# A change to a kernel

A Trainium2 kernel in raw Bass. Each change is traced through the code before it is run; then its result is given, and at the end why.

## The inputs

From the reference program:

~~~python
kernel_name = 'mk_vit_tower_d1_tok_img768_r4_5d4c5c'
~~~

The reference program's inputs, by name, type and shape:

~~~text
x: float32 [16, 3, 112, 112]
L0_tok_conv1_w: float32 [64, 3, 3, 3]
L0_tok_conv1_b: float32 [64]
L0_tok_gn1_g: float32 [64]
L0_tok_gn1_b: float32 [64]
L0_tok_rconv1_w: float32 [64, 64, 3, 3]
L0_tok_rconv1_b: float32 [64]
L0_tok_gn2_g: float32 [64]
L0_tok_gn2_b: float32 [64]
L0_tok_rconv2_w: float32 [64, 64, 3, 3]
L0_tok_rconv2_b: float32 [64]
L0_tok_proj_w: float32 [192, 64, 16, 16]
L0_tok_proj_b: float32 [192]
L0_tok_row_emb: float32 [256, 192]
L0_tok_col_emb: float32 [256, 192]
L0_attn_Wqkv: float32 [192, 576]
L0_attn_bqkv: float32 [576]
L0_attn_Wproj: float32 [192, 192]
L0_attn_bproj: float32 [192]
L0_ffn_gumbel_weights: float32 [3]
L0_ffn_n1l_g: float32 [192]
L0_ffn_n1l_b: float32 [192]
L0_ffn_n1s_g: float32 [192]
L0_ffn_n1s_b: float32 [192]
L0_ffn_w_qkv: float32 [192, 576]
L0_ffn_w_proj: float32 [192, 192]
L0_ffn_b_proj: float32 [192]
L0_ffn_n2l_g: float32 [192]
L0_ffn_n2l_b: float32 [192]
L0_ffn_n2s_g: float32 [192]
L0_ffn_n2s_b: float32 [192]
L0_ffn_w_fc1: float32 [192, 768]
L0_ffn_b_fc1: float32 [768]
L0_ffn_w_fc2: float32 [768, 192]
L0_ffn_b_fc2: float32 [192]
~~~

## The kernel

This version passes the check below. Parts that the changes do not touch are left out, as marked.

~~~python
import concourse.bass as bass
from concourse import mybir
from contextlib import ExitStack
import numpy as np
F32, F16 = mybir.dt.float32, mybir.dt.float16
ALU, ACT = mybir.AluOpType, mybir.ActivationFunctionType
B, C, P, CH, E = 16, 3, 16, 64, 192
HP = 7
ROWS = B * HP
NPAT = ROWS * HP
SL, WD = 9, 18
PAD = SL * WD
HALF = 8 * P
U = 8
Q = 4
UNITS = NPAT // U
GU = 14
GROUPS = UNITS // GU
G = GU * U
FU = E // U
RUN = (U - 1) * PAD + 8 * WD + P
PLANE = (NPAT + 2 * U + 1) * PAD
# ... lines 23 to 25 left out
TR = 55
DENSE = SL * P
NCH = 6
CHN = [22, 22, 21, 21, 21, 21]
CHS = [sum(CHN[:c]) for c in range(NCH)]
WCH = max(CHN)
W1_READY = W_READY = 9
class Chain:
    def __init__(self, eng, sem, base):
        self.eng, self.sem, self.at = eng, sem, base
    def did(self, ins):
        ins.then_inc(self.sem, 1)
# ... lines 38 to 44 stand in the diff
        def sb(name, shape, dt=F32):
            return ctx.enter_context(nc.sbuf_tensor("sb_" + name, shape, dt))
        def sem(name):
            return ctx.enter_context(nc.semaphore(name))
        whi = sb("whi", [128, HALF, E], F16)
        wlo = sb("wlo", [128, 2, WCH, E], F16)
        arena = sb("arena", [128, 2, 2 * G * HALF], F16)
        g2 = arena[:, :, :].rearrange("p b (h g n) -> p b h g n", h=2, g=G)
        f32q = sb("f32q", [128, U * DENSE])
        g1f = f32q[:, 0:U * HALF].rearrange("p (g n) -> p g n", g=U)
        ghl = [sb(f"ghl_{i}", [128, 2, U * PAD], F16) for i in range(2)]
        g2f = sb("g2f", [128, U, HALF])
# ... lines 57 to 67 left out
        gsc = [sb(f"gsc_{s}", [128, w]) for s, w in enumerate(wide)]
        gsh = [sb(f"gsh_{s}", [128, w]) for s, w in enumerate(wide)]
        wid = sb("wid", [128, 2, 3, U])
        eps = sb("eps", [128, 2, U])
# ... lines 72 to 77 stand in the diff
        xhl = b0[0:ROWS, n:n + 12 * 7 * PAD].rearrange("p (q n) -> p q n", q=12)
        n += 12 * 7 * PAD
        fws = b0[:, n:n + 1536].rearrange("p (h t m) -> p h t m", h=2, t=6)
        n += 1536
        tws = b0[:, n:n + 2 * TR].rearrange("p (h m) -> p h m", h=2)
        n += 2 * TR
# ... lines 84 to 86 left out
        wlst = b1[:, 0:HALF * E].rearrange("p (n e) -> p n e", n=HALF)
        stage = [f32q[:, :], b1[:, HALF * E:HALF * E + 2 * U * DENSE].bitcast(F32)]
        wv = wlo[0:TR, :, :, :].rearrange("p a b c -> p (a b c)").bitcast(F32)
        tev = [wv[:, i * U * DENSE:(i + 1) * U * DENSE].rearrange("p (e n) -> p e n", e=U) for i in range(2)]
        wst = whi[:, 0:24, :].rearrange("p a c -> p (a c)").bitcast(F32)
        rst32, fst32 = wst[:, 0:768], wst[:, 768:1536]
        tst32, w1st32 = wst[:, 1536:1536 + TR], wst[0:KC, 1600:1728]
# ... lines 94 to 101 left out
        s_wld, s_xld, s_wprep, s_w1s = sem("weights_loaded"), sem("x_loaded"), sem("weights_prepared"), sem("w1_placed")
        s_cst, s_xvar, s_xstd, s_xz, s_xhl, s_xch = (sem("constants"), sem("x_var"), sem("x_std"), sem("x_zeroed"),
                                               sem("x_split"), sem("x_chain"))
        s_scr, s_zero, s_padz = sem("x_stored"), sem("zero_tile"), sem("pads_zeroed")
        s_wid = sem("parameters_widened")
        s_pld = [sem(f"proj_loaded{i}") for i in range(2)]
        s_psp, s_fold, s_tps = sem("proj_split"), sem("fold_done"), sem("t_done")
        s_whi, s_wlo, s_tev = sem("w_hi"), sem("w_lo_done"), sem("t_evacuated")
        s_ts = [sem(f"t_stored{i}") for i in range(2)]
        s_wst = sem("w_lo_stored")
        s_wch = [sem(f"w_chunk{i}") for i in range(2)]
        s_im = [sem(f"im_loaded{i}") for i in range(2)]
        s_c1, s_rc = sem("conv1_done"), sem("rconv_done")
        s_ms, s_st, s_rd = ([sem(f"{n}{s}") for s in (1, 2)] for n in ("moments", "group_means", "means_read"))
        s_dch, s_pch, s_sh = ([sem(f"{n}{s}") for s in (1, 2)] for n in ("dve_chain", "pool_chain", "affine"))
# ... lines 117 to 122 stand in the diff
            with eng.Fori(0, (GROUPS - 1) // 2) as i:
                group(2 * i + 1, 1, False)
                group(2 * i + 2, 0, False)
        def over_units(eng, g, pair, first):
            pair(g * GU, 0, first)
            with eng.Fori(1, GU // 2) as j:
                pair(g * GU + 2 * j, j, False)
        @block.sync
        def _(sp):
# ... lines 132 to 137 left out
            def load_proj(n, p):
                sp.dma_start(stage[p], a["proj"][:, bass.ds(n * (U * DENSE), U * DENSE)]).then_inc(s_pld[p], 16)
# ... lines 140 to 145 left out
            def fold_io(i, p, last):
                n = 2 * i + p
                if not last:
                    sp.wait_ge(s_psp, 2 * n + 2)
                    load_proj(n + 2, p)
                sp.wait_ge(s_tev, 3 * n + 3)
                sp.dma_start(bass.AP(tensor=ts.tensor, offset=n * (U * TR * DENSE),
                                     ap=[[DENSE, TR], [TR * DENSE, U], [1, DENSE]]),
                             tev[p][:, :, :]).then_inc(s_ts[p], 16)
            with sp.Fori(0, 3) as i:
                for p in range(2):
                    fold_io(i, p, False)
            sp.wait_ge(s_xch, 42)
            for c in range(C):
                sp.dma_start(xs.rearrange("(r w) (c n) -> r c w n", w=7, c=C)[:, c], xt[:, c]).then_inc(s_scr, 16)
            sp.wait_ge(s_xhl, 13)
            for h in range(2):
                sp.dma_start(bass.AP(tensor=scr, offset=h * 6 * PLANE, ap=[[7 * PAD, ROWS], [PLANE, 6], [1, 7 * PAD]]),
                             xhl[:, 6 * h:6 * h + 6, :]).then_inc(s_scr, 16)
            sp.wait_ge(s_zero, 1)
# ... lines 166 to 180 stand in the diff
                                 bass.AP(tensor=scr, offset=u * (U * PAD) + kx,
                                         ap=[[PLANE, 12], [WD, 2], [1, RUN]])).then_inc(s_im[p], 16)
# ... lines 183 to 188 stand in the diff
                             wlod.ap()[:, CHS[c] * E:(CHS[c] + CHN[c]) * E]).then_inc(s_wch[c % 2], 16)
            def group(g, b, first):
                if not first:
                    sp.wait_ge(s_wst, 16)
                for j in range(GU // 2):
                    for p in range(2):
                        u = g * GU + 2 * j + p
                        sp.wait_ge(s_c1, 2 * u + 3)
                        load_im(u + 2, p)
                    if not first and j < NCH:
                        load_chunk(g, j)
# ... lines 200 to 215 stand in the diff
            gp.memset(half_neg[:, :], -0.5).then_inc(s_cst, 1)
            gp.memset(half_pos[:, :], 0.5).then_inc(s_cst, 1)
            gp.memset(eps[:, 0, :], 0.0).then_inc(s_cst, 1)
            gp.memset(eps[:, 1, :], EPS * WS * WS).then_inc(s_cst, 1)
# ... lines 220 to 255 left out
        def _(act):
            def fold_step(i, p, first):
# ... lines 258 to 263 left out
                if not first:
                    act.wait_ge(s_ts[p], 16 * i)
# ... lines 266 to 303 left out
            act.sem_inc(s_g2, 4)
# ... lines 305 to 310 left out
        def _(pe):
# ... lines 312 to 328 left out
            def fold_step(i, p, first):
                n = 2 * i + p
                pe.wait_ge(s_psp, 2 * n + 2)
                for q in range(2):
                    if not first:
                        pe.wait_ge(s_wlo, 2 * (n - 2) + q + 1)
# ... lines 335 to 349 left out
            def conv1(q, p):
                v = im[p][:, :].rearrange("p (g r w) -> p g r w", g=U, r=SL)
                nc.tensor.matmul(c1[q][:, :], w1s[:, :], v[:, q * Q:q * Q + Q, 0:8, 0:P], start=True, stop=True)
                nc.tensor.matmul(c1[q][0:CH, :].rearrange("p (g n) -> p g n", g=Q)[:, :, 0:P], w1s[:, 0:CH],
                                 v[:, q * Q:q * Q + Q, 8, 0:P], start=True, stop=True).then_inc(s_c1, 1)
# ... lines 355 to 367 left out
            def chunk_waits(g, c):
# ... lines 369 to 371 left out
                pe.wait_ge(s_wch[c % 2], 16 * ((NCH // 2) * (g - 1) + c // 2 + 1))
            def emit(u, q, p, g, b, first, im_count, s_idx=None):
# ... lines 374 to 378 left out
                if s_idx is not None and s_idx >= 4:
# ... lines 380 to 382 left out
                    lo, hi = (CHS[c] + (CHN[c] * (part + x)) // 4 for x in range(2))
# ... lines 384 to 387 left out
                if last is not None and part == 3:
                    last.then_inc(s_pj if c == NCH - 1 else s_pc, 1)
                    if c == NCH - 1:
                        pe.sem_inc(s_pc, 1)
# ... lines 392 to 412 left out
            pe.sem_inc(s_c1, 1)
            pe.sem_inc(s_pc, 2)
            pe.sem_inc(s_pj, 1)
            pe.wait_ge(s_w1s, 32)
            pe.wait_ge(s_im[0], 96)
            pe.wait_ge(s_tev, 3 * FU)
            pe.wait_ge(s_wlo, 2 * FU)
# ... lines 420 to 428 left out
            for c in range(NCH):
                chunk_waits(GROUPS, c)
                last = run(project(0, CHS[c], CHS[c] + CHN[c]))
                last.then_inc(s_pj if c == NCH - 1 else s_pc, 1)
        @block.vector
        def _(dve):
# ... lines 435 to 438 left out
            v.tensor_tensor(tst32[:, TR - 1:TR], par[:, 0:1], par[:, 6:7], ALU.add).then_inc(s_wprep, 1)
            dve.wait_ge(s_wprep, 1)
            n = 1
            for src, dst in ((rst32, rws), (fst32, fws), (tst32, tws), (w1st32, w1hl)):
                hi, lo = (dst[:, k].rearrange("p a b -> p (a b)") if len(dst.shape) == 4 else dst[:, k, :] for k in range(2))
                v.tensor_scalar(hi, src, WS, None, ALU.mult).then_inc(s_wprep, 1)
                dve.wait_ge(s_wprep, n + 1)
                v.scalar_tensor_tensor(lo, src, WS, hi, ALU.mult, ALU.subtract).then_inc(s_wprep, 1)
                n += 2
            assert n == W1_READY == W_READY
            def proj_split(i, p, first):
# ... lines 450 to 453 left out
                hi, lo = (ghl[p][:, h, :].rearrange("p (r w) -> p r w", w=WD)[:, :, 1:17] for h in range(2))
                src = stage[p].rearrange("p (r w) -> p r w", w=P)
                v.tensor_scalar(hi, src, WS, None, ALU.mult).then_inc(s_psp, 1)
                dve.wait_ge(s_psp, 2 * n + 1)
                v.scalar_tensor_tensor(lo, src, WS, hi, ALU.mult, ALU.subtract).then_inc(s_psp, 1)
            def w_lo(i, p):
                n = 2 * i + p
                for q in range(2):
                    dve.wait_ge(s_whi, 2 * n + q + 1)
                    sl = bass.ds(n * U + q * Q, Q)
                    v.scalar_tensor_tensor(wlst[:, :, sl].rearrange("p n e -> p e n"),
                                           rc[p][q][:, :].rearrange("p (e n) -> p e n", e=Q), 1.0 / WS,
                                           whi[:, :, sl].rearrange("p n e -> p e n"), ALU.mult,
                                           ALU.subtract).then_inc(s_wlo, 1)
# ... lines 468 to 486 left out
            v.tensor_scalar(xsd[:, 2, :], xsd[:, 1, :], 1e-6, float(P) ** 0.5, ALU.add, ALU.mult).then_inc(s_xvar, 1)
# ... lines 488 to 496 left out
            for q in range(6):
                c, pr = q // 2, q % 2
                src = xt[:, c].rearrange("p w (r k j) -> p w r k j", k=2, j=P)[:, :, :, pr, :]
                dst = [xhl[:, 6 * h + q, :].rearrange("p (w r j) -> p w r j", w=7, r=SL)[:, :, 1:9, 1:17]
                       for h in range(2)]
                v.tensor_copy(dst[0], src).then_inc(s_xhl, 1)
                dve.wait_ge(s_xhl, 2 * q + 2)
                v.tensor_tensor(dst[1], src, dst[0], ALU.subtract).then_inc(s_xhl, 1)
# ... lines 505 to 520 left out
            dve.wait_ge(s_tps, FU)
            dve.wait_ge(s_padz, 3)
            dve.wait_ge(s_scr, 16 * 8)
            v.sem_inc(s_rd[0], 1)
            v.sem_inc(s_rd[1], 1)
            v.sem_inc(s_pjr, 1)
            v.sem_inc(s_sp2, 2)
            def channel_stats(stage_, s, n0, src, at):
                for m in range(Q):
                    v.bn_stats(bn6[s][:, at + m, :], src[:, m * HALF:(m + 1) * HALF]).then_inc(s_dch[stage_], 1)
            def moments(stage_, s, n0):
# ... lines 532 to 538 left out
                v.scalar_tensor_tensor(ms[s][:, 1, :, :], b6[:, :, :, 2], 2.0 / HALF, ms[s][:, 1, :, :], ALU.mult,
                                       ALU.add).then_inc(s_ms[stage_], 1)
            def read_means(stage_, s, n):
                dve.wait_ge(s_st[stage_], n + 1)
                v.tensor_tensor(mst[s][:, :, :], st[:, 0:2 * wide[s]].rearrange("p (a b) -> p a b", a=2),
                                eps[:, :, 0:wide[s]], ALU.add).then_inc(s_rd[stage_], 1)
            def split1(k, q, p):
                dve.wait_ge(s_g1, k + 1)
                src = g1f[:, q * Q:q * Q + Q, :].rearrange("p g (r w) -> p g r w", w=P)
                hi, lo = (ghl[p][:, h, :].rearrange("p (g r w) -> p g r w", g=U, r=SL)[:, q * Q:q * Q + Q, :, 1:17]
# ... lines 549 to 555 left out
                for half, to, at in parts:
                    ins = v.tensor_tensor(lo[half, :, to, :], src[half, :, at, :], hi[half, :, to, :], ALU.subtract)
                ins.then_inc(s_sp1, 1)
            def split2(k, q, buf, slot):
                dve.wait_ge(s_g2, k + 5)
                src = g2f[:, q * Q:q * Q + Q, :]
                hi, lo = (g2[:, buf, h, bass.ds(slot, Q), :] for h in range(2))
                v.tensor_copy(hi, src).then_inc(s_sp2h, 1)
                dve.wait_ge(s_sp2h, k + 1)
                v.tensor_tensor(lo, src, hi, ALU.subtract).then_inc(s_sp2, 1)
            def group(g, b, first):
# ... lines 567 to 588 left out
                def pair(u0, j, first, head):
                    for p in range(2):
                        for q in range(2):
                            if head and p == 1 and q == 1:
                                dve.wait_ge(s_pj, g if not first else 1)
                            slot(u0 + p, q, p, j, head, first)
                pair(g * GU, 0, first, True)
                with dve.Fori(1, GU // 2) as j:
                    pair(g * GU + 2 * j, j, False, False)
            def tokens(g):
                dve.wait_ge(s_pj, g + 2)
                dve.wait_ge(s_emb, 16 * g + 16)
# ... lines 601 to 611 left out
            dve.wait_ge(s_wst, 16)
            with dve.Fori(0, (GROUPS - 1) // 2) as i:
                group(2 * i + 1, 1, False)
                tokens(2 * i)
                group(2 * i + 2, 0, False)
                tokens(2 * i + 1)
            K = 2 * UNITS
            dve.wait_ge(s_rc, K)
            channel_stats(1, N2[1], None, rc[1][1], Q)
            moments(1, N2[1], 10 * (UNITS - 1) + 8)
# ... lines 622 to 627 stand in the diff
NH, HS = 12, 16
HID = 4 * E
HC = E // 2
# ... lines 631 to 637 stand in the diff
        def sem(name):
            return ctx.enter_context(nc.semaphore("t_" + name))
        ident = sb("ident", [128, 128])
        ones = sb("ones", [1, 128])
        khalf = sb("khalf", [128, NT])
# ... lines 643 to 652 stand in the diff
        mrow = sb("mrow", [1, E])
        pjb = sb("pjb", [1, E])
        embt = sb("embt", [128, NT, E])
        xst = sb("xst", [128, NT, C * P * P])
        xsT = [sb(f"xsT{i}", [128, 6, 128]) for i in range(2)]
        h = sb("h", [128, NT, E])
        xn = sb("xn", [128, NT, E])
        x2 = xst[:, :, 0:E]
# ... lines 661 to 664 left out
        xT = sb("xT", [HC, 2, NTOK])
        qkT = big[0:HC, 6144:6144 + 4 * NTOK].rearrange("p (m n) -> p m n", m=4)
        vt = big[:, 10240:10240 + 2 * NT * E].rearrange("p (i j n) -> p i j n", j=HT, n=2 * HS)
        kb = [sb(f"kb{i}", [HC, 2, 2, HT, TI]) for i in range(2)]
# ... lines 669 to 674 left out
        yT = sb("yT", [HC, 2, 128])
        wqkv = [sb(f"wqkv{i}", [HC, 2, 3 * E]) for i in range(2)]
        wpr = [sb(f"wpr{i}", [HC, 2, E]) for i in range(3)]
        qb = sb("qb", [HC, 4])
        vb = sb("vb", [1, E])
        lnp = sb("lnp", [HC, 2, 8])
        w1 = sb("w1", [HC, 2, HID])
        b1 = sb("b1", [128, 6])
        w2 = sb("w2", [128, 6, E])
        w2v = sb("w2v", [128, 3, 6, E])
# ... lines 685 to 700 stand in the diff
        y_p, y_c, yt_p, yt_c, o_p, o_c = (sem("y_psum"), sem("y_done"), sem("yT_psum"), sem("yT_copied"),
                                          sem("o_psum"), sem("o_added"))
        h_p, h_c, m_p, m_c = sem("hid_psum"), sem("hid_gelu"), sem("mlp_psum"), sem("mlp_added")
        block = ctx.enter_context(nc.Block())
# ... lines 705 to 723 stand in the diff
            ld(wpr[1][:, :, :], a["wproj2"].rearrange("(k p) n -> p k n", k=2))
            ld(qb[:, :], a["qkb"])
            ld(vb[:, :], a["vb"])
            ld(lnp[:, :, :], a["lnp"])
            ld(w1[:, :, :], a["w1"].rearrange("(k p) n -> p k n", k=2))
# ... lines 729 to 752 stand in the diff
                nc.gpsimd.tensor_tensor(rs[:, t:t + 1], ve[:, t:t + 1], khalf[:, 0:1], ALU.pow).then_inc(ln_r[n], 1)
            def kblocks(at, t):
                n = at * NT + t
                pool.wait_ge(qk_c, 8 * at + 8)
                if n >= 2:
                    pool.wait_ge(sc_p, n - 1)
                for i in range(2):
                    for k in range(2):
                        src = qkT[:, 2 + k, t * 128 + 64 * i:t * 128 + 64 * i + TI]
                        ins = nc.gpsimd.tensor_tensor(
                            kb[n % 2][:, i, k, :, :], src.unsqueeze(1).broadcast_to((HC, HT, TI)),
                            hmask[:, :].unsqueeze(2).broadcast_to((HC, HT, TI)), ALU.mult)
                ins.then_inc(kb_r, 1)
# ... lines 766 to 776 stand in the diff
                        rstd(2, t - 2)
        @block.scalar
        def _(act):
            act.wait_ge(d_w, 16 * NW)
            def copy(dst, src, done, **kw):
                nc.scalar.activation(dst, src, ACT.Identity if kw else ACT.Copy, **kw).then_inc(done, 1)
            for k in range(3):
                act.wait_ge(wrt_p, k + 1)
                for j in range(2):
                    copy(wrT[:, 2 * k + j, :], bank[k][:, j * E:(j + 1) * E], wrt_c)
            for t in range(NT):
                for k in range(2):
                    act.wait_ge(xt_p, 2 * t + k + 1)
                    n = (4, 2)[k]
# ... lines 791 to 796 stand in the diff
                    for k in range(2):
                        kw = {}
                        if g is not None:
                            c = g + (0 if t < NT // 2 else 2)
                            kw = dict(scale=lnp[:, k, c:c + 1], bias=lnp[:, k, c + 1:c + 2])
                        copy(xT[:, k, t * 128:(t + 1) * 128], bank[t % 4][0:HC, k * 128:(k + 1) * 128], ln_tc, **kw)
            def attention(at):
                for m in range(4):
                    for hf in range(2):
# ... lines 806 to 808 left out
                        copy(qkT[:, m, 512 * hf:512 * hf + 512], bank[4 + n % 4][0:HC, :], qk_c, **kw)
                for i in range(NT):
                    act.wait_ge(v_p, NT * at + i + 1)
                    src = bank[i % 4][:, 0:2 * E].rearrange("p (a j n) -> p a j n", a=2, j=HT)
                    copy(vt[0:64, 2 * i:2 * i + 2, :, 0:HS], src[0:64, :, :, 0:HS], v_c)
                    for k in range(2):
                        copy(vt[64:128, 2 * i + k, :, HS:2 * HS], src[64:128, 1 - k, :, HS:2 * HS], v_c)
                def exp(t):
                    n = at * NT + t
                    act.wait_ge(sc_r, n + 1)
                    nc.scalar.activation(pr[n % 2][:, :, 0:TI], pr[n % 2][:, :, 0:TI], ACT.Exp).then_inc(ex, 1)
                exp(0)
                exp(1)
                for t in range(NT + 1):
                    n = at * NT + t
                    if t < NT:
                        for k in range(2):
                            act.wait_ge(pt_p, 2 * n + k + 1)
                            m = (4, 2)[k]
                            copy(pT[:, 4 * k:4 * k + m, :], bank[4 + k][:, 0:m * 128].rearrange("p (a b) -> p a b", a=m), pt_c)
                    if t >= 1:
                        act.wait_ge(yt_p, n)
                        copy(yT[:, :, :], bank[7][0:HC, 0:256].rearrange("p (a b) -> p a b", a=2), yt_c)
                    if t + 2 < NT:
                        exp(t + 2)
            act.wait_ge(vz, 1)
# ... lines 835 to 840 left out
            for v in range(4):
                for j in range(6):
# ... lines 843 to 845 left out
                    nc.scalar.activation(hid[v % 2][:, j, :], bank[n % 4][:, :], ACT.Gelu, bias=b1[:, j:j + 1],
                                         scale=1.0).then_inc(h_c, 1)
                    n += 1
        @block.tensor
# ... lines 850 to 856 stand in the diff
                        last = nc.tensor.transpose(bank[k][:, j * E + e * HC:j * E + (e + 1) * HC],
# ... lines 858 to 868 stand in the diff
                    for j in range((4, 2)[k]):
                        m = 4 * k + j
# ... lines 871 to 877 stand in the diff
                    xt(t + 1)
                pe.wait_ge(xt_c, 2 * t + 2)
                if t >= 4:
                    pe.wait_ge(tk_c, t - 3)
                o = bank[4 + t % 4][:, 0:E]
                mm(o, ones[:, :], brow[:, 0, :], start=True, stop=False)
                for m in range(6):
                    last = mm(o, xsT[t % 2][:, m, :], wrT[:, m, :], start=False, stop=(m == 5))
                last.then_inc(tk_p, 1)
            def transposed(n, m):
                for t in range(NT):
# ... lines 889 to 891 left out
                    for k in range(2):
                        last = nc.tensor.transpose(bank[t % 4][0:HC, k * 128:(k + 1) * 128],
                                                   xn[:, t, k * HC:(k + 1) * HC], ident[:, :])
                    last.then_inc(ln_tp, 1)
            def attention(at, n_tc):
# ... lines 897 to 939 left out
                for t in range(NT + 1):
# ... lines 941 to 949 left out
                    if t >= 1:
# ... lines 951 to 953 left out
                        for k in range(2):
                            last = nc.tensor.transpose(bank[7][0:HC, k * 128:(k + 1) * 128], y[:, k * HC:(k + 1) * HC],
                                                       ident[:, :])
# ... lines 957 to 959 left out
                    if t < NT:
                        for j in range(HT):
                            if j % 4 == 0:
                                pe.wait_ge(pt_c, 2 * n + j // 4 + 1)
                            for i in range(2):
                                last = mm(bank[6][64 * i:64 * i + 64, j * 2 * HS:(j + 1) * 2 * HS],
                                          pT[:, j, 64 * i:64 * i + 64], vt[:, 2 * t + i, j, :], start=True, stop=True)
                        last.then_inc(y_p, 1)
                    if t >= 1:
                        pe.wait_ge(yt_c, n)
                        small = at == 1 and t - 1 >= NT // 2
                        wp = wpr[at + small]
                        o = bank[7][:, 256:256 + E]
                        mm(o, ones[:, :], brow[:, 1 + at + small, :], start=True, stop=False)
# ... lines 974 to 982 stand in the diff
            keep = (E, E, E // 2, E // 3)
            def hidden(v):
                for j in range(6):
# ... lines 986 to 988 left out
                    ks = [(k, min(HC, keep[v] - HC * k)) for k in range(2) if keep[v] > HC * k]
                    for x, (k, c) in enumerate(ks):
                        last = mm(bank[n % 4][:, :], w1[0:c, k, j * 128:(j + 1) * 128],
                                  xT[0:c, k, 512 * (v > 0):512 * (v > 0) + 512], start=(x == 0), stop=(x == len(ks) - 1))
                    last.then_inc(h_p, 1)
            def second(v):
                pe.wait_ge(h_c, 6 * v + 6)
                w = keep[v]
                for t in range(4):
                    o = bank[4 + t]
                    if v == 1:
                        pe.wait_ge(m_c, t + 1)
                    if v <= 1:
                        mm(o[:, 0:E], ones[:, :], brow2[:, v, :], start=True, stop=False, skip_group_check=True)
# ... lines 1003 to 1013 left out
        def _(dve):
            v = nc.vector
            count = [0]
            def link(ins):
                count[0] += 1
                ins.then_inc(dch, 1)
                dve.wait_ge(dch, count[0])
            def variance(n, t, x):
                link(v.bn_stats(st6[:, t, :], x[:, t, :]))
                link(v.bn_aggr(mv[:, t, :], st6[:, t, :]))
                v.tensor_scalar(ve[:, t:t + 1], mv[:, t, 1:2], EPS, None, ALU.add).then_inc(ln_v[n], 1)
            def normed(n, t, x, dst):
# ... lines 1026 to 1047 stand in the diff
            for i, c in enumerate((E, E // 2, E // 3)):
                link(v.tensor_scalar(mrow[:, 0:c], mrow[:, 0:c], gw[0:1, i:i + 1], None, ALU.add))
            link(v.tensor_tensor(brow[:, 3, :], brow[:, 2, :], mrow[:, :], ALU.mult))
            link(v.tensor_tensor(brow2[:, 1, :], brow2[:, 0, :], mrow[:, :], ALU.mult))
            link(v.tensor_scalar(wpr[2][:, :, :], wpr[1][:, :, :], gw[0:HC, 0:1], None, ALU.mult))
# ... lines 1053 to 1073 stand in the diff
                    dve.wait_ge(sc_p, n + 1)
                    if n >= 2:
                        dve.wait_ge(pt_p, 2 * (n - 1))
                    p, m = pr[n % 2], mx[n % 2]
                    src = [bank[2 * (n % 2) + k][:, 0:HT * TI].rearrange("p (a b) -> p a b", a=HT) for k in range(2)]
                    heads = [slice(HT * k, HT * k + HT) for k in range(2)]
                    if at == 0:
                        for k in range(2):
                            ins = v.tensor_tensor(p[:, heads[k], 0:TI], src[k],
                                                  causal[:, :].unsqueeze(1).broadcast_to((128, HT, TI)), ALU.add)
                        link(ins)
                        src = [p[:, heads[k], 0:TI] for k in range(2)]
                    for k in range(2):
                        ins = v.tensor_reduce(m[:, heads[k]], src[k], AX.X, ALU.max)
                    link(ins)
                    for k in range(2):
                        ins = v.tensor_tensor(p[:, heads[k], 0:TI], src[k],
                                              m[:, heads[k]].unsqueeze(2).broadcast_to((128, HT, TI)), ALU.subtract)
# ... lines 1092 to 1094 left out
                for t in range(NT + 1):
                    n = at * NT + t
                    if t < NT:
                        dve.wait_ge(ex, n + 1)
                        link(v.tensor_reduce(sm[n % 2][:, :], pr[n % 2][:, :, 0:TI], AX.X, ALU.add))
# ... lines 1100 to 1103 left out
                    if t < NT:
                        dve.wait_ge(y_p, n + 1)
                        dve.wait_ge(dch, count[0])
                        v.tensor_tensor(y[:, :].rearrange("p (a b) -> p a b", a=NH),
                                        bank[6][:, 0:E].rearrange("p (a b) -> p a b", a=NH),
                                        ri[n % 2][:, :].unsqueeze(2).broadcast_to((128, NH, HS)), ALU.mult).then_inc(y_c, 1)
                    if t >= 1:
                        dve.wait_ge(o_p, n)
                        v.tensor_tensor(x[:, t - 1, :], x[:, t - 1, :], bank[7][:, 256:256 + E], ALU.add).then_inc(o_c, 1)
                        dve.wait_ge(o_c, n)
                        norms(at, t - 1)
            def norms(at, t):
                if at == 0:
                    if t < NT:
                        variance(1, t, h)
                    if 1 <= t <= NT:
                        normed(1, t - 1, h, x2)
                        dve.wait_ge(ln_x[1], t)
                        variance(2, t - 1, x2)
                    if t >= 2:
                        normed(2, t - 2, x2, xn)
                else:
                    if t < NT:
                        variance(3, t, x2)
                    if 1 <= t <= NT:
                        normed(3, t - 1, x2, xn)
                        ins = v.tensor_tensor(h[:, t - 1, :], h[:, t - 1, :], x2[:, t - 1, :], ALU.add)
                        if t == NT:
                            link(ins)
# ... lines 1133 to 1137 left out
            for half in range(2):
                for t in range(4):
                    dve.wait_ge(m_p, t + 1 if half == 0 else 12 + t + 1)
                    n = 4 * half + t
                    v.tensor_tensor(h[:, n, :], h[:, n, :], bank[4 + t][:, 0:E], ALU.add).then_inc(m_c, 1)
def build_program(nc, a, out):
# ... lines 1144 to 1151 stand in the diff
    o["x"] = inp["x"].reshape(B, C, HP, P, HP, P).transpose(1, 0, 2, 4, 3, 5).reshape(C, ROWS, HP, P * P)
    names = ("conv1_b", "gn1_g", "gn1_b", "rconv1_b", "gn2_g", "gn2_b", "rconv2_b")
    o["params"] = np.stack([np.concatenate([tokp[n], tokp[n]]) for n in names], 1)
    r1 = tokp["rconv1_w"].transpose(1, 2, 3, 0)
    r2 = tokp["rconv2_w"].transpose(0, 2, 3, 1)
    rb, fb = np.zeros((2, CH, 2, 3, 2, CH), r1.dtype), np.zeros((2, CH, 2, 3, 2, CH), r1.dtype)
    for slot, hin, hout, ky in ((0, 0, 1, 0), (0, 1, 0, 0), (0, 1, 1, 1), (1, 0, 0, 1), (1, 0, 1, 2), (1, 1, 0, 2)):
        rb[hin, :, slot, :, hout] = r1[:, ky]
        fb[hin, :, slot, :, hout] = r2[:, 2 - ky, ::-1]
    o["rbands"], o["fbands"] = rb.reshape(128, 768), fb.reshape(128, 768)
    w1 = tokp["conv1_w"]
    tb = np.zeros((2, CH, TR), w1.dtype)
    for half in range(2):
        tb[half, :, 27 * half:27 * half + 27] = w1.reshape(CH, 27)
    o["tband"] = tb.reshape(128, TR)
    wb = np.zeros((KC, 2, CH), w1.dtype)
    for kx in range(3):
        for c in range(C):
            for dy in range(4):
                par, up = dy % 2, dy // 2
                rows = [kx * 24 + (6 * k + 2 * c + par) * 2 + up for k in range(2)] + [KA + kx * 12 + (2 * c + par) * 2 + up]
                for half in range(2):
                    if 0 <= dy - half <= 2:
                        wb[rows, half] = w1[:, c, dy - half, kx]
# ... lines 1176 to 1188 left out
    at = []
# ... lines 1190 to 1193 left out
    pos = np.zeros((2, 64, 2, E), tokp["row_emb"].dtype)
# ... lines 1195 to 1227 left out
~~~

## The check

Each version is built for the chip and then run in the instruction-level simulator with its race detector on. The run must end, and the outputs must be finite and agree with the reference within bounds. A version can fail by a data race, a semaphore race, a deadlock, NaN or inf, wrong values, a read of memory that it has not written, or a refusal by the build. The simulator fills memory that was never written with NaN and refuses most reads of bytes that still belong to an earlier tile.

## Change 1, to the kernel above

~~~diff
--- before.py
+++ after.py
@@ -38,7 +38,7 @@
         self.at = self.at + 1
     def wait(self):
         self.eng.wait_ge(self.sem, self.at)
-def build_front(nc, a, emb, xs, ts):
+def build_front(nc, a, emb, xs, ts, wrd):
     scr = nc.dram_tensor("x_planes", (12, PLANE), F16)
     wlod = nc.dram_tensor("w_lo", (128, HALF * E), F16)
     with ExitStack() as ctx:
@@ -72,6 +72,13 @@
         half_neg = sb("half_neg", [128, U])
         half_pos = sb("half_pos", [128, 21])
         tok = sb("tok", [G, E])
+        COL = TR // C * DENSE
+        b1f = arena[0:E // 2, 1, :].bitcast(F32)
+        tc_ = [b1f[:, i * 2 * COL:(i + 1) * 2 * COL].rearrange("p (e t n) -> p e t n", e=2, n=DENSE) for i in range(2)]
+        n = 4 * COL
+        wr = b1f[:, n:n + 2 * (C * P * P + 1)].rearrange("p (e n) -> p e n", e=2)
+        n += 2 * (C * P * P + 1)
+        tbias = b1f[:, n:n + 2 * DENSE].rearrange("p (e n) -> p e n", e=2)
         b0, b1 = arena[:, 0, :], arena[:, 1, :]
         n = 2 * C * 7 * 256
         xt = b0[0:ROWS, 0:n].bitcast(F32).rearrange("p (c w n) -> p c w n", c=C, w=7)
@@ -117,6 +124,8 @@
         s_g1, s_sp1h, s_sp1 = sem("gelu1_done"), sem("split1_hi"), sem("split1_done")
         s_g2, s_sp2h, s_sp2 = sem("gelu2_done"), sem("split2_hi"), sem("split2_done")
         s_pc, s_pj, s_pjr, s_emb = sem("chunk_used"), sem("projected"), sem("tokens_out"), sem("emb_stored")
+        s_tc, s_tb = [sem(f"fold_colour{i}") for i in range(2)], sem("fold_bias")
+        s_tcd, s_wz, s_wr = sem("colour_summed"), sem("wr_sums"), sem("wr_stored")
         block = ctx.enter_context(nc.Block())
         def over_groups(eng, group):
             group(0, 0, True)
@@ -166,15 +175,6 @@
             for n, k in ((NPAT, U), (NPAT + U, U), (NPAT + 2 * U, 1)):
                 sp.dma_start(bass.AP(tensor=scr, offset=n * PAD, ap=[[PLANE, 12], [1, k * PAD]]),
                              zt[:, 0:k * PAD]).then_inc(s_scr, 16)
-            with sp.Fori(3, FU // 2 - 1) as i:
-                for p in range(2):
-                    fold_io(i, p, False)
-            for p in range(2):
-                fold_io(FU // 2 - 1, p, True)
-            sp.wait_ge(s_wlo, 2 * FU)
-            sp.dma_start(wlod.ap(), b1[:, 0:HALF * E]).then_inc(s_wst, 16)
-            sp.wait_ge(s_scr, 16 * 8)
-            sp.sem_inc(s_emb, 16)
             def load_im(u, p):
                 for kx in range(3):
                     sp.dma_start(im[p][24 * kx:24 * kx + 24, 0:RUN],
@@ -183,6 +183,17 @@
                     sp.dma_start(im[p][KA + 12 * kx:KA + 12 * kx + 12, 0:RUN],
                                  bass.AP(tensor=scr, offset=u * (U * PAD) + kx,
                                          ap=[[PLANE, 6], [WD, 2], [1, RUN]])).then_inc(s_im[p], 16)
+            with sp.Fori(3, FU // 2 - 1) as i:
+                for p in range(2):
+                    fold_io(i, p, False)
+            sp.wait_ge(s_scr, 16 * 8)
+            load_im(0, 0)
+            load_im(1, 1)
+            for p in range(2):
+                fold_io(FU // 2 - 1, p, True)
+            sp.wait_ge(s_wlo, 2 * FU)
+            sp.dma_start(wlod.ap(), b1[:, 0:HALF * E]).then_inc(s_wst, 16)
+            sp.sem_inc(s_emb, 16)
             def load_chunk(g, c):
                 sp.wait_ge(s_pc, (g - 1) * NCH + c + 1)
                 sp.dma_start(wlo[:, c % 2, 0:CHN[c], :].rearrange("p n e -> p (n e)"),
@@ -200,16 +211,32 @@
                 if not first:
                     sp.wait_ge(s_pjr, g + 1)
                     sp.dma_start(emb[bass.ds((g - 1) * G, G), :], tok[:, :]).then_inc(s_emb, 16)
-            load_im(0, 0)
-            load_im(1, 1)
             over_groups(sp, group)
-            for c in range(NCH):
+            def load_colour(c):
+                for e in range(2):
+                    for half in range(2):
+                        n = 27 * half + 9 * c
+                        sp.dma_start(tc_[c % 2][:, e, 9 * half:9 * half + 9, :].rearrange("p t n -> p (t n)"),
+                                     ts[e * (E // 2):(e + 1) * (E // 2), n:n + 9, :].rearrange("e t n -> e (t n)")
+                                     ).then_inc(s_tc[c % 2], 16)
+            sp.wait_ge(s_ts[0], 16 * (FU // 2))
+            sp.wait_ge(s_ts[1], 16 * (FU // 2))
+            load_chunk(GROUPS, 0)
+            load_chunk(GROUPS, 1)
+            for e in range(2):
+                sp.dma_start(tbias[:, e, :], ts[e * (E // 2):(e + 1) * (E // 2), TR - 1, :]).then_inc(s_tb, 16)
+            load_colour(0)
+            load_colour(1)
+            for c in range(2, NCH):
                 load_chunk(GROUPS, c)
+            sp.wait_ge(s_tcd, 1)
+            load_colour(2)
+            sp.wait_ge(s_tcd, C)
+            sp.dma_start(wrd.rearrange("(e p) n -> p e n", e=2), wr).then_inc(s_wr, 16)
             sp.wait_ge(s_pjr, GROUPS + 1)
             sp.dma_start(emb[(GROUPS - 1) * G:NPAT, :], tok[:, :]).then_inc(s_emb, 16)
             sp.wait_ge(s_emb, 16 * GROUPS + 16)
-            sp.wait_ge(s_ts[0], 16 * (FU // 2))
-            sp.wait_ge(s_ts[1], 16 * (FU // 2))
+            sp.wait_ge(s_wr, 16)
         @block.gpsimd
         def _(pool):
             gp = nc.gpsimd
@@ -622,6 +649,30 @@
             read_means(1, N2[1], UNITS - 1)
             for k in (K - 3, K - 2, K - 1):
                 split2(k, k % 2, 0, (2 * GU + k - K) * Q)
+            dve.wait_ge(s_pj, GROUPS)
+            v.memset(wr, 0.0).then_inc(s_wz, 1)
+            n = 1
+            for c in range(C):
+                dve.wait_ge(s_tc[c % 2], 16 * 4 * (c // 2 + 1))
+                for ky in range(3):
+                    for kx in range(3):
+                        for py in range(2):
+                            d = py - ky + 1
+                            half, off = (0, (d + 1) // 2) if d % 2 else (1, d // 2)
+                            lo, hi = max(0, kx - 1), min(P, P + kx - 1)
+                            for e in range(2):
+                                T = tc_[c % 2][:, e].rearrange("p t (s x) -> p t s x", x=P)
+                                o = wr[:, e, c * P * P:(c + 1) * P * P].rearrange("p (r k x) -> p r k x", k=2, x=P)
+                                o = o[:, :, py, lo:hi]
+                                dve.wait_ge(s_wz, max(1, n - 1))
+                                v.tensor_tensor(o, o, T[:, 9 * half + 3 * ky + kx, off:off + 8, lo - kx + 1:hi - kx + 1],
+                                                ALU.add).then_inc(s_wz, 1)
+                                n += 1
+                if c == 0:
+                    dve.wait_ge(s_tb, 32)
+                    v.tensor_reduce(wr[:, :, C * P * P:], tbias[:, :, :].unsqueeze(2), mybir.AxisListType.X, ALU.add)
+                dve.wait_ge(s_wz, n)
+                v.sem_inc(s_tcd, 1)
             tokens(GROUPS - 1)
 NT = 8
 TI = HP * HP
@@ -631,7 +682,7 @@
 HT = NH // 2
 NTOK = NT * 128
 LOWEST = float(np.finfo(np.float32).min)
-def build_tail(nc, a, emb, xs, ts, out):
+def build_tail(nc, a, emb, xs, wrd, out):
     with ExitStack() as ctx:
         def sb(name, shape, dt=F32):
             return ctx.enter_context(nc.sbuf_tensor("tl_" + name, shape, dt))
@@ -643,10 +694,8 @@
         hmask = sb("hmask", [HC, HT])
         causal = sb("causal", [128, TI])
         pos = sb("pos", [128, 2, E])
-        big = sb("big", [128, 2 * TR * 144])
-        tl = big[0:HC, :].rearrange("p (e t n) -> p e t n", e=2, t=TR)
-        wr = sb("wr", [HC, 2, C * P * P])
-        wrb = sb("wrb", [HC, 2])
+        big = sb("big", [128, 10240 + 2 * NT * E])
+        wr = sb("wr", [HC, 2, C * P * P + 1])
         wrT = sb("wrT", [128, 6, E])
         brow = sb("brow", [1, 5, E])
         brow2 = sb("brow2", [1, 2, E])
@@ -685,16 +734,17 @@
         gw = sb("gw", [128, 3])
         hid = [big[:, i * 3072:(i + 1) * 3072].rearrange("p (j n) -> p j n", j=6) for i in range(2)]
         bank = [ctx.enter_context(nc.psum_tensor(f"bank{i}", [128, 512], F32)) for i in range(8)]
-        d_w, d_tl, d_x, d_out = sem("weights"), sem("tl"), sem("tokens"), sem("out")
+        d_w, d_wb, d_tl, d_out = sem("weights"), sem("weights_of_branches"), sem("residual_weights"), sem("out")
+        d_x = [sem(f"tokens{k}") for k in range(NT // 2)]
         zer = sem("zeroed")
         dch, pch = sem("dve_chain"), sem("pool_chain")
         wprep = sem("wprep")
-        wrs, wrt_p, wrt_c = sem("wr_sum"), sem("wrT_psum"), sem("wrT_copied")
+        wrt_p, wrt_c = sem("wrT_psum"), sem("wrT_copied")
         AX = mybir.AxisListType
         xt_p, xt_c, tk_p, tk_c = sem("xT_psum"), sem("xT_copied"), sem("tok_psum"), sem("tok_done")
         ln_v, ln_r, ln_x = ([sem(f"{n}{k}") for k in range(4)] for n in ("ln_var", "ln_rstd", "ln_x"))
         ln_tp, ln_tc = sem("ln_t_psum"), sem("ln_t_copied")
-        vz = sem("values_zeroed")
+        vz, prp = sem("values_zeroed"), sem("gated_weights")
         qk_p, qk_c, v_p, v_c = sem("qk_psum"), sem("qk_copied"), sem("v_psum"), sem("v_copied")
         kb_r, sc_p, sc_r, ex, pt_p, pt_c = (sem("kblocks"), sem("scores"), sem("scores_shifted"), sem("exp"),
                                            sem("pT_psum"), sem("pT_copied"))
@@ -705,19 +755,28 @@
         @block.sync
         def _(sp):
             def ld(dst, src):
-                sp.dma_start(dst, src).then_inc(d_w, 16)
-            for e in range(2):
-                sp.dma_start(tl[:, e], ts[e * HC:(e + 1) * HC]).then_inc(d_tl, 16)
-            sp.wait_ge(zer, 6)
-            for i in range(2):
-                sl = slice(64 * i, 64 * i + TI)
-                sp.dma_start(xst[sl, :, :], xs.rearrange("(t i n) e -> i n t e", i=2, n=TI)[i]).then_inc(d_x, 16)
-                sp.dma_start(embt[sl, :, :], emb.rearrange("(t i n) e -> i n t e", i=2, n=TI)[i]).then_inc(d_x, 16)
+                sp.dma_start(dst, src).then_inc(done, 16)
+            done = d_w
+            sp.dma_start(wr[:, :, :], wrd.rearrange("(e p) n -> p e n", e=2)).then_inc(d_tl, 16)
             ld(ident[:, :], a["ident"])
+            ld(pos[:, :, :], a["pos"])
+            ld(pjb[:, :], a["proj_b"])
+            ld(brow[:, 1:3, :], a["brow"])
+            ld(brow2[:, 0, :], a["b2"])
+            for k in range(NT // 2):
+                for i in range(2):
+                    for dst, src in ((xst, xs), (embt, emb)):
+                        width = src.shape[1]
+                        n = 2 - (k == NT // 2 - 1 and i == 1)
+                        sp.dma_start(dst[64 * i:64 * i + 64, 2 * k:2 * k + n, :],
+                                     bass.AP(tensor=src.tensor, offset=(4 * k + i) * TI * width,
+                                             ap=[[width, 64], [2 * TI * width, n], [1, width]])).then_inc(d_x[k], 16)
+            for dst, src in ((xst, xs), (embt, emb)):
+                sp.dma_start(dst[64:64 + TI, NT - 1, :], src[NPAT - TI:NPAT, :]).then_inc(d_x[NT // 2 - 1], 16)
+                sp.dma_start(dst[64 + TI:128, NT - 1, :], src[0:64 - TI, :]).then_inc(d_x[NT // 2 - 1], 16)
+            done = d_wb
             ld(hmask[:, :], a["hmask"])
             ld(causal[:, :], a["causal"])
-            ld(pos[:, :, :], a["pos"])
-            ld(pjb[:, :], a["proj_b"])
             ld(wqkv[0][:, :, :], a["wqkv1"].rearrange("(k p) n -> p k n", k=2))
             ld(wqkv[1][:, :, :], a["wqkv2"].rearrange("(k p) n -> p k n", k=2))
             ld(wpr[0][:, :, :], a["wproj1"].rearrange("(k p) n -> p k n", k=2))
@@ -729,24 +788,19 @@
             ld(b1[:, :], a["b1"])
             ld(w2[:, :, :], a["w2"].rearrange("(k p) n -> p k n", p=128))
             ld(gw[:, :], a["gw"])
-            ld(brow[:, 1:3, :], a["brow"])
-            ld(brow2[:, 0, :], a["b2"])
             for t in range(NT):
                 sp.wait_ge(m_c, t + 1)
                 for i in range(2):
                     sp.dma_start(out[2 * t + i], h[64 * i:64 * i + TI, t, :]).then_inc(d_out, 16)
             sp.wait_ge(d_out, 16 * 2 * NT)
-        NW = 18
+        NW, NWB = 5, 13
         @block.gpsimd
         def _(pool):
-            nc.gpsimd.memset(xst[:, :, :], 0.0).then_inc(zer, 1)
-            nc.gpsimd.memset(embt[:, :, :], 0.0).then_inc(zer, 1)
             nc.gpsimd.memset(khalf[:, :], -0.5).then_inc(zer, 1)
             nc.gpsimd.memset(ones[:, :], 1.0).then_inc(zer, 1)
             for i in range(2):
                 nc.gpsimd.memset(pr[i][:, :, :], 0.0).then_inc(zer, 1)
-            pool.wait_ge(zer, 6)
-            pool.wait_ge(wrs, 1)
+            pool.wait_ge(zer, 4)
             nc.gpsimd.memset(vt[:, :, :, :], 0.0).then_inc(vz, 1)
             def rstd(n, t):
                 pool.wait_ge(ln_v[n], t + 1)
@@ -766,11 +820,11 @@
             for t in range(NT):
                 rstd(0, t)
             for at in range(2):
-                kblocks(at, 0)
-                kblocks(at, 1)
+                for t in range(3):
+                    kblocks(at, t)
                 for t in range(NT + 2):
-                    if t + 2 < NT:
-                        kblocks(at, t + 2)
+                    if t + 3 < NT:
+                        kblocks(at, t + 3)
                     if 1 <= t <= NT:
                         rstd(1 if at == 0 else 3, t - 1)
                     if at == 0 and t >= 2:
@@ -791,6 +845,7 @@
                     if t >= 2 and k == 0:
                         act.wait_ge(tk_p, t - 1)
                     copy(xsT[t % 2][:, 4 * k:4 * k + n, :], bank[2 * (t % 2) + k][:, 0:n * 128].rearrange("p (a b) -> p a b", b=128), xt_c)
+            act.wait_ge(d_wb, 16 * NWB)
             def transposed(n, g=None):
                 for t in range(NT):
                     act.wait_ge(ln_tp, n * NT + t + 1)
@@ -850,7 +905,8 @@
         def _(pe):
             mm = nc.tensor.matmul
             pe.wait_ge(d_w, 16 * NW)
-            pe.wait_ge(wrs, 1)
+            pe.wait_ge(zer, 4)
+            pe.wait_ge(d_tl, 16)
             for k in range(3):
                 for j in range(2):
                     for e in range(2):
@@ -858,11 +914,13 @@
                                                    wr[:, e, (2 * k + j) * 128:(2 * k + j + 1) * 128], ident[0:HC, 0:HC])
                 last.then_inc(wrt_p, 1)
             for e in range(2):
-                last = nc.tensor.transpose(bank[3][0:1, e * HC:(e + 1) * HC], wrb[:, e:e + 1], ident[0:HC, 0:HC])
+                last = nc.tensor.transpose(bank[3][0:1, e * HC:(e + 1) * HC], wr[:, e, C * P * P:], ident[0:HC, 0:HC])
             last.then_inc(wrt_p, 1)
             pe.wait_ge(wrt_c, 6)
             pe.wait_ge(wprep, 1)
             def xt(t):
+                if t % 2 == 0:
+                    pe.wait_ge(d_x[t // 2], 64 + 64 * (t == NT - 2))
                 for k in range(2):
                     if t >= 2:
                         pe.wait_ge(xt_c, 2 * (t - 2) + k + 1)
@@ -871,7 +929,6 @@
                         last = nc.tensor.transpose(bank[2 * (t % 2) + k][:, j * 128:(j + 1) * 128],
                                                    xst[:, t, m * 128:(m + 1) * 128], ident[:, :])
                     last.then_inc(xt_p, 1)
-            pe.wait_ge(d_x, 64)
             xt(0)
             for t in range(NT):
                 if t + 1 < NT:
@@ -974,9 +1031,11 @@
                         for k in range(2):
                             last = mm(o, yT[:, k, :], wp[:, k, :], start=False, stop=(k == 1))
                         last.then_inc(o_p, 1)
+            pe.wait_ge(d_wb, 16 * NWB)
             transposed(0, 0)
             attention(0, 2 * NT)
             transposed(1, 2)
+            pe.wait_ge(prp, 1)
             attention(1, 4 * NT)
             transposed(2, 3)
             pe.wait_ge(ln_tc, 6 * NT)
@@ -1026,22 +1085,26 @@
                 dve.wait_ge(ln_r[n], t + 1)
                 v.tensor_scalar(dst[:, t, :], x[:, t, :], mv[:, t, 0:1], rs[:, t:t + 1], ALU.subtract,
                                 ALU.mult).then_inc(ln_x[n], 1)
-            link(v.memset(wr[:, :, :], 0.0))
-            dve.wait_ge(d_tl, 32)
-            for e in range(2):
-                T = tl[:, e].rearrange("p t (s x) -> p t s x", x=P)
-                W = wr[:, e, :].rearrange("p (c r k x) -> p c r k x", c=C, k=2, x=P)
-                for ky in range(3):
-                    for kx in range(3):
-                        for py in range(2):
-                            d = py - ky + 1
-                            half, off = (0, (d + 1) // 2) if d % 2 else (1, d // 2)
-                            lo, hi = max(0, kx - 1), min(P, P + kx - 1)
-                            row = 27 * half + 3 * ky + kx
-                            o = W[:, :, :, py, lo:hi]
-                            link(v.tensor_tensor(o, o, T[:, row:row + 19:9, off:off + 8, lo - kx + 1:hi - kx + 1], ALU.add))
-            v.tensor_reduce(wrb[:, :], tl[:, :, TR - 1, :], AX.X, ALU.add).then_inc(wrs, 1)
             dve.wait_ge(d_w, 16 * NW)
+            dve.wait_ge(wrt_p, 4)
+            v.tensor_tensor(brow[:, 0, :], bank[3][0:1, 0:E], pjb[:, :], ALU.add).then_inc(wprep, 1)
+            def token(t):
+                dve.wait_ge(tk_p, t + 1)
+                v.tensor_tensor(h[:, t, :], bank[4 + t % 4][:, 0:E], embt[:, t, :], ALU.add).then_inc(tk_c, 1)
+                dve.wait_ge(tk_c, t + 1)
+                variance(0, t, h)
+                if t >= 1:
+                    normed(0, t - 1, h, xn)
+            dve.wait_ge(zer, 4)
+            for k in range(NT // 2):
+                dve.wait_ge(d_x[k], 64 + 64 * (k == NT // 2 - 1))
+                tiles = embt[:, 2 * k:2 * k + 2, :]
+                for m in range(2):
+                    link(v.tensor_tensor(tiles, tiles, pos[:, m, :].unsqueeze(1).broadcast_to((128, 2, E)), ALU.add))
+                for t in (2 * k, 2 * k + 1):
+                    token(t)
+            normed(0, NT - 1, h, xn)
+            dve.wait_ge(d_wb, 16 * NWB)
             for i in range(3):
                 v.tensor_scalar(w2v[:, i, :, :], w2[:, :, :], gw[:, i:i + 1], None, ALU.mult)
             link(v.memset(mrow[:, :], 0.0))
@@ -1053,21 +1116,7 @@
             for i, c in ((1, HC), (2, E // 3)):
                 link(v.scalar_tensor_tensor(wpr[2][0:c, 0, 0:c], wpr[1][0:c, 0, 0:c], gw[0:c, i:i + 1],
                                             wpr[2][0:c, 0, 0:c], ALU.mult, ALU.add))
-            dve.wait_ge(wrt_p, 4)
-            v.tensor_tensor(brow[:, 0, :], bank[3][0:1, 0:E], pjb[:, :], ALU.add).then_inc(wprep, 1)
-            dve.wait_ge(d_x, 64)
-            dve.wait_ge(zer, 6)
-            for k in range(2):
-                link(v.tensor_tensor(embt[:, :, :], embt[:, :, :], pos[:, k, :].unsqueeze(1).broadcast_to((128, NT, E)),
-                                     ALU.add))
-            for t in range(NT):
-                dve.wait_ge(tk_p, t + 1)
-                v.tensor_tensor(h[:, t, :], bank[4 + t % 4][:, 0:E], embt[:, t, :], ALU.add).then_inc(tk_c, 1)
-                dve.wait_ge(tk_c, t + 1)
-                variance(0, t, h)
-                if t >= 1:
-                    normed(0, t - 1, h, xn)
-            normed(0, NT - 1, h, xn)
+            v.sem_inc(prp, 1)
             def attention(at, x):
                 def soft(t):
                     n = at * NT + t
@@ -1144,8 +1193,9 @@
     emb = nc.dram_tensor("scratch_emb", (NPAT, E), F32).ap()
     xs = nc.dram_tensor("scratch_x", (NPAT, C * P * P), F32).ap()
     ts = nc.dram_tensor("scratch_fold", (E, TR, SL * P), F32).ap()
-    build_front(nc, a, emb, xs, ts)
-    build_tail(nc, a, emb, xs, ts, out)
+    wrd = nc.dram_tensor("scratch_residual", (E, C * P * P + 1), F32).ap()
+    build_front(nc, a, emb, xs, ts, wrd)
+    build_tail(nc, a, emb, xs, wrd, out)
 def layout(inp):
     o = {}
     tokp = {k[7:]: v for k, v in inp.items() if k.startswith("L0_tok_")}
~~~

### Trace

1. Hunks in order.
- `build_front` gains `wrd`; views `tc_`, `wr`, `tbias` are cut from `arena[0:96, 1, :]`; six semaphores are new.
- Front SP: `load_im(0,0)`, `load_im(1,1)` move before the last two `fold_io`; `load_colour`, bias loads, chunk order and the `wrd` store are added.
- Front DVE: memset of `wr`, 108 adds and one reduce before `tokens(GROUPS - 1)`.
- Tail memory: `tl`, `wrb` go, `big` shrinks, `wr` is 769 wide.
- Tail SP: `d_w`/`d_wb` split, `d_x` per tile pair, 64-row loads; Pool's memsets of `xst`, `embt` go.
- Tail Pool: `kblocks` one further ahead; waits on `wrs` and `zer` change.
- Tail ACT/PE/DVE: new waits `d_wb`, `prp`, `d_x[k]`; token work precedes the gated weights.

2. Space of the views, in fp32. A half of `arena` is 2*112*128 = 28672 fp16 = 14336 fp32. COL = 18*144 = 2592; two `tc_` take 10368, `wr` 1538 reaches 11906, `tbias` 288 reaches 12194. It fits, with no overlap among the views.

3. Does the last group still need `arena` half 1? GROUPS = 7; groups 1, 3, 5 use half 1, group 6 uses half 0, and the final `project(0, ...)` reads half 0. So half 1 is last read by the projection of group 5. `s_pj` starts at 1, so that projection's matmul raises it to 7. DVE has `dve.wait_ge(s_pj, GROUPS)` before `v.memset(wr, 0.0)`. SP must be ordered too: `load_chunk(GROUPS, 1)` waits `s_pc` 38, whose final step is a bare `pe.sem_inc`, and the Trainium skill (PSUM page) says a sequencer increment is no completion signal. A stronger edge exists: SP finished `group(6)`, which waits `s_pjr` 7. With the initial increment that is `tokens(5)`, which waited `s_pj` 7, attached to the matmul. The increment inside `tokens` is left out, but it is the only source that lets that printed wait pass. Closed for both writers.

4. Colour loads. Each `load_colour` issues 4 DMAs, 64 on `s_tc[c % 2]`. DVE waits 64, 64, then 128 for c = 2. `load_colour(2)` overwrites `tc_[0]` after `s_tcd` 1, sent after `dve.wait_ge(s_wz, n)`, with n = 37 covering all 36 adds of colour 0. The source `ts` is complete: `s_ts[0]` and `s_ts[1]` at 16*12. Rows n = 27*half + 9*c match `row:row + 19:9` of the old code; index 9*half + 3*ky + kx agrees.

5. Is the add chain ordered? Memset gives `s_wz` 1. Add m runs with n = m and waits max(1, m-1), so add m-2 has completed. Adds alternate e, hence m-1 touches the other e's bytes and m-2 is the last with the same e. Add 1 waits 1, add 3 waits 2, add 37 (colour 1) waits 36, add 108 waits 107; then the wait for 109 precedes the third `s_tcd`. Shapes: out [96, 8, hi-lo], T slice the same; off is 0 or 1, and off+8 is at most 9. Both inputs start on partition 0.

6. The reduce carries no increment. Its output is `wr[:, :, 768:]`, shape [96,2,1], input [96,2,1,144]: legal. It follows the memset's wait and `s_tb` 32 (two DMAs). SP stores `wr` after `s_tcd` 3, which follows waits on later DVE adds; the DVE is strict FIFO by the tensor-engine page of the Trainium skill, so those completions cover it.

7. Could the front stall? SP loads chunks 0 and 1, bias and colours 0 and 1; chunk 2 needs `s_pc` 39, from PE's final loop, which needs the finished splits and `s_wch`, not the colour sums. DVE sums 0 and 1, SP then sees `s_tcd` 1 and sends colour 2, DVE ends, SP stores, DVE runs `tokens(6)`, SP gets `s_pjr` 8. `s_emb` still totals 128. No cycle.

8. The hoisted `load_im`. It reads `scr` after `s_scr` 128: 3 + 2 + 3 = 8 DMAs, all issued earlier. PE waits for `s_im[0]` at 96, six DMAs. Where `im` is allocated, and who zeroes it if anyone, is in left-out lines; no printed line gives it another use during the fold.

9. Tail counts. `d_w`: ident, pos, pjb, brow, brow2 = 5. `d_wb`: hmask, causal, two wqkv, two wpr, qb, vb, lnp, w1, b1, w2, gw = 13. Both constants agree. `done` is read by closure at call time, so the switch works.

10. Token loads replace the zeroing. For k = 0, i = 0: images 0 and 2, 64 rows each. Last: k = 3, i = 0 gives images 12 and 14, rows 686 to 749; i = 1 has n = 1, rows 637 to 700. Tile 7's second half loads rows 735 to 783 into partitions 64 to 112 and rows 0 to 14 into 113 to 127. Every byte is written and inside 784 rows. Increments are 64, and 128 for k = 3; PE waits 128 at t = 6, DVE 128 at k = 3. Padding rows are now finite tokens. Do they leak? Keys are cut to TI and `pr` is memset so its columns 49 to 63 are zero; output stores only TI rows. They do not.

11. Start of the tail. PE waits `zer` 4 (khalf, ones, two pr), `d_tl` 16, then transposes; the bias uses `wr[:, e, 768:]`, [96,1]. DVE waits `d_w` and `wrt_p` 4, writes `brow[:, 0]`, raises `wprep`; PE then begins `xt(0)`, so bank 3 is not written while read. Tokens 0 and 1 then proceed; `tk_c` and `ln_r` have the same producers.

12. Late weights. Does anyone read `gw` products early? `wpr[2]` and `brow[:, 3]` are used only with at = 1, after `pe.wait_ge(prp, 1)`. The bare `v.sem_inc(prp, 1)` stands after `link`, which waits for completion of each linked product. `w2v` lacks its own increment but precedes linked DVE work and is read only in `second`. Pool reads `hmask` after `qk_c`, raised by ACT after `d_wb`. `vt` spans 10240 to 13312 of `big`, exactly its new size; the old reason for `wrs`, the `tl` alias, is gone.

13. Pool prefetch. Iteration t now does `kblocks(t + 3)`, waiting `sc_p` at*8 + t + 2, before `rstd(1, t - 1)`. DVE needs `rstd(1, t - 1)` in its loop step t + 1, where `ex` for t + 1 already implies scores t + 1 finished. t = 0 needs scores 1; t = 4 needs scores 5 before `kblocks(7)`; t = 5 and above have none. kb reuse stays guarded by scores n - 2. The score code is partly left out, but this dependence is by data. No cycle is found.

14. Weighing: no printed line gives a fault. The riskiest new access is `load_colour` writing `arena` half 1, closed by `sp.wait_ge(s_pjr, g + 1)` through `tokens(5)`. Residual doubt lies in the hidden placement of `im`. The forecast is that the version passes.

Verdict before the run: it passes the check (chance of passing: 86 in 100).

### Result

The version passed the check.

## Why change 1 passed

A near version failed with a semaphore race:

~~~text
SemaphoreRace: DVE (I-8485) waits for semaphore $153 fold_colour >= 96, which can be met by SP (I-1102) (incremented it to 16), SP (I-1103) (incremented it to 32), SP (I-1104) (incremented it to 48), SP (I-1105) (incremented it to 64), SP (I-1106) (incremented it to 80), SP (I-1107) (incremented it to 96) and also by SP (I-1106) (incremented it to 80), SP (I-1107) (incremented it to 96), SP (I-1108) (incremented it to 112), SP (I-1109) (incremented it to 128), SP (I-1110) (incremented it to 144), SP (I-1111) (incremented it to 160): on hardware the wait may pass after either.
~~~

From that version to this one (the hunks that bear on the fault; 2 others are left out):

~~~diff
--- before.py
+++ after.py
@@ -125,5 +125,6 @@
         s_g2, s_sp2h, s_sp2 = sem("gelu2_done"), sem("split2_hi"), sem("split2_done")
         s_pc, s_pj, s_pjr, s_emb = sem("chunk_used"), sem("projected"), sem("tokens_out"), sem("emb_stored")
-        s_tc, s_tcd, s_wz, s_wr = sem("fold_colour"), sem("colour_summed"), sem("wr_zeroed"), sem("wr_stored")
+        s_tc, s_tb = [sem(f"fold_colour{i}") for i in range(2)], sem("fold_bias")
+        s_tcd, s_wz, s_wr = sem("colour_summed"), sem("wr_sums"), sem("wr_stored")
         block = ctx.enter_context(nc.Block())
         def over_groups(eng, group):
@@ -218,5 +219,5 @@
                         sp.dma_start(tc_[c % 2][:, e, 9 * half:9 * half + 9, :].rearrange("p t n -> p (t n)"),
                                      ts[e * (E // 2):(e + 1) * (E // 2), n:n + 9, :].rearrange("e t n -> e (t n)")
-                                     ).then_inc(s_tc, 16)
+                                     ).then_inc(s_tc[c % 2], 16)
             sp.wait_ge(s_ts[0], 16 * (FU // 2))
             sp.wait_ge(s_ts[1], 16 * (FU // 2))
@@ -224,5 +225,5 @@
             load_chunk(GROUPS, 1)
             for e in range(2):
-                sp.dma_start(tbias[:, e, :], ts[e * (E // 2):(e + 1) * (E // 2), TR - 1, :]).then_inc(s_tc, 16)
+                sp.dma_start(tbias[:, e, :], ts[e * (E // 2):(e + 1) * (E // 2), TR - 1, :]).then_inc(s_tb, 16)
             load_colour(0)
             load_colour(1)
@@ -653,5 +654,5 @@
             n = 1
             for c in range(C):
-                dve.wait_ge(s_tc, 16 * (2 + 4 * (c + 1)))
+                dve.wait_ge(s_tc[c % 2], 16 * 4 * (c // 2 + 1))
                 for ky in range(3):
                     for kx in range(3):
@@ -669,4 +670,5 @@
                                 n += 1
                 if c == 0:
+                    dve.wait_ge(s_tb, 32)
                     v.tensor_reduce(wr[:, :, C * P * P:], tbias[:, :, :].unsqueeze(2), mybir.AxisListType.X, ALU.add)
                 dve.wait_ge(s_wz, n)
~~~

The weakest place is how DVE learns that a colour has landed. SP issues `load_colour(0)` and `load_colour(1)` back to back, so eight DMAs can be in flight together.

In the near version the two bias loads and all colours shared `s_tc`, and the first wait was `16 * (2 + 4 * (c + 1))`, 96 at c = 0. The message names I-1102 to I-1107 as one set of six increments that reaches 96 and I-1106 to I-1111 as another. By issue order the first two are likely the bias loads, I-1104 to I-1107 colour 0 and I-1108 to I-1111 colour 1.

The deciding rule, in the message and on the Trainium skill's DMA page, is that DMAs in flight on one semaphore can fill each other's count; the page asks for one semaphore per in-flight slot.

Here `.then_inc(s_tc[c % 2], 16)` separates colours 0 and 1, and `s_tb` holds only the two bias loads awaited at 32. Colour 2 reuses `s_tc[0]`, but `sp.wait_ge(s_tcd, 1)` holds it until DVE has passed its wait for 64 and finished colour 0. Each wait therefore has one set of increments: 64, 64, then 128. The near fault is a real hazard on a chip by that page; no chip run is shown.

The trace in hindsight. Step 4 decided it: it counted four DMAs per colour, waits of 64, 64 and 128, and colour 2 held behind `s_tcd` 1. It used that gate for the overwrite of `tc_[0]` and never asked whether in-flight loads could meet one another's waits, the risk shown by the near version's run.

Step 8 rests partly on left-out lines about `im`, and step 13 on partly hidden score code; steps 3 and 7 also lean on the unprinted increment inside `tokens`, and step 7 on the left-out lines of `chunk_waits`. The pass settles these doubts for the simulator only.

To carry over. When a change puts several DMAs in flight and waits for them one group at a time, check for each wait that no later group sharing its semaphore can be issued before that wait has passed or the increments that it counts have all arrived.
